# A change to a kernel

A Trainium2 kernel in Tile. Each change is traced through the code before it is run; then its result is given, and at the end why.

## The inputs

From the reference program:

~~~python
kernel_name = 'mk_adj_preln_d2_adj_512_86c548'
def setup_inputs(seed: int = 0):
    np.random.seed(seed)
    _w = jnp.asarray
    def _rec_inputs():
        import jax
        import jax.numpy as jnp
        _gk = jax.random.key(seed)
        x = -0.0003929 + 0.9999 * jax.random.normal(jax.random.fold_in(_gk, 1), (32, 512, 512), jnp.float32)
        _w = (1.0 + jnp.arange(512, dtype=jnp.float32)) ** -0.5
        _w = _w / _w.mean()
        _pij = jnp.clip(0.0078125 * _w[:, None] * _w[None, :], 0.0, 1.0)
        _a = jax.random.uniform(jax.random.fold_in(_gk, 2), (512, 512)) < _pij
        _a = jnp.logical_or(_a, jnp.eye(512, dtype=bool))
        _af = _a.astype(jnp.float32)
        _af = _af * jax.random.uniform(jax.random.fold_in(_gk, 3), (512, 512), jnp.float32, 0.05, 1)
        adj = _af
        return x, adj
    x, adj = _rec_inputs()
    def _L0_gnn_setup():
        import jax, jax.numpy as jnp
        import numpy as np
        B, N, D, O = (8, 4096, 512, 512)
        key = jax.random.key(seed)
        k1, k2, k3, k4 = jax.random.split(key, 4)
        x = jax.random.normal(k1, (B, N, D), dtype=jnp.float32)
        adj = jax.random.uniform(k2, (N, N), dtype=jnp.float32)
        weight = jax.random.normal(k3, (D, O), dtype=jnp.float32) * 0.02
        bias = jax.random.normal(k4, (O,), dtype=jnp.float32) * 0.02
        return {'x': x, 'adj': adj, 'weight': weight, 'bias': bias}
    _L0_gnn_all = _L0_gnn_setup()
    _L0_gnn_in = {k: v for k, v in _L0_gnn_all.items() if k in ('weight', 'bias', )}
    del _L0_gnn_all
    def _L1_gnn_setup():
        import jax, jax.numpy as jnp
        import numpy as np
        B, N, D, H = (4, 2048, 512, 8)
        HD = D // H
        key = jax.random.key(seed)
        ks = jax.random.split(key, 10)
        x = jax.random.normal(ks[0], (B, N, D), dtype=jnp.float32)
        adj = (jax.random.uniform(ks[1], (N, N)) < 0.1).astype(jnp.float32)
        s = 1.0 / np.sqrt(D)
        Wq = jax.random.normal(ks[2], (D, D), dtype=jnp.float32) * s
        Wk = jax.random.normal(ks[3], (D, D), dtype=jnp.float32) * s
        Wv = jax.random.normal(ks[4], (D, D), dtype=jnp.float32) * s
        Wo = jax.random.normal(ks[5], (D, D), dtype=jnp.float32) * s
        bq = jnp.zeros((D,), jnp.float32)
        bk = jnp.zeros((D,), jnp.float32)
        bv = jnp.zeros((D,), jnp.float32)
        bo = jnp.zeros((D,), jnp.float32)
        return {'x': x, 'adj': adj, 'Wq': Wq, 'bq': bq, 'Wk': Wk, 'bk': bk, 'Wv': Wv, 'bv': bv, 'Wo': Wo, 'bo': bo}
    _L1_gnn_all = _L1_gnn_setup()
    _L1_gnn_in = {k: v for k, v in _L1_gnn_all.items() if k in ('Wq', 'bq', 'Wk', 'bk', 'Wv', 'bv', 'Wo', 'bo', )}
    del _L1_gnn_all
    return {
        "x": x,
        "adj": adj,
        "L0_gnn_weight": _L0_gnn_in["weight"],
        "L0_gnn_bias": _L0_gnn_in["bias"],
        "L1_gnn_Wq": _L1_gnn_in["Wq"],
        "L1_gnn_bq": _L1_gnn_in["bq"],
        "L1_gnn_Wk": _L1_gnn_in["Wk"],
        "L1_gnn_bk": _L1_gnn_in["bk"],
        "L1_gnn_Wv": _L1_gnn_in["Wv"],
        "L1_gnn_bv": _L1_gnn_in["bv"],
        "L1_gnn_Wo": _L1_gnn_in["Wo"],
        "L1_gnn_bo": _L1_gnn_in["bo"],
    }
~~~

## The kernel

This version passes the check below.

~~~python
from contextlib import ExitStack
import concourse.bass as bass
import concourse.tile as tile
from concourse import mybir
from concourse.masks import make_identity
from concourse._compat import with_exitstack
F32 = mybir.dt.float32
I32 = mybir.dt.int32
U32 = mybir.dt.uint32
AF = mybir.ActivationFunctionType
ALU = mybir.AluOpType
AX = mybir.AxisListType
PSUM = bass.MemoryType.PSUM
DRAM = bass.MemoryType.DRAM
P = 128
HD = 64
EPS = 1e-5
NEG = 1e9
@with_exitstack
def gnn_two_layers(ctx: ExitStack, tc: tile.TileContext, x, adj, w0, b0, wq, bq, wk, bk, wv, bv, wo, bo, out):
    nc = tc.nc
    B, N, D = x.shape
    C = N // P
    DC = D // P
    keep = ctx.enter_context(tc.tile_pool(name="keep", bufs=1))
    idx = keep.tile([P, C, 8], U32, name="idx")
    flag = keep.tile([1, 1], I32, name="flag")
    adjT = keep.tile([P, C, N], F32, name="adjT")
    ident = keep.tile([P, P], F32, name="ident")
    ones = keep.tile([P, P], F32, name="ones")
    make_identity(nc, ident)
    nc.gpsimd.memset(ones, 1.0)
    with ExitStack() as tmp:
        look = tmp.enter_context(tc.tile_pool(name="look", bufs=1))
        ps_l = tmp.enter_context(tc.tile_pool(name="ps_l", bufs=2, space=PSUM))
        mask = look.tile([P, C, N], F32, name="mask")
        nc.sync.dma_start(mask, adj.rearrange("(c p) m -> p c m", p=P))
        sums = look.tile([P, 4], F32, name="sums")
        for i, (w, v) in enumerate([(wq, bq), (wk, bk)]):
            t = look.tile([P, DC, D], F32, name="wt", bufs=2)
            nc.scalar.dma_start(t, w.rearrange("(c p) o -> p c o", p=P))
            nc.scalar.activation(t, t, AF.Square, accum_out=sums[:, 2 * i:2 * i + 1])
            t = look.tile([P, DC], F32, name="bt", bufs=2)
            nc.gpsimd.dma_start(t, v.rearrange("(c p) -> p c", p=P))
            nc.scalar.activation(t, t, AF.Square, accum_out=sums[:, 2 * i + 1:2 * i + 2])
        for m in range(C):
            pt = ps_l.tile([P, C, P], F32, name="pt")
            for c in range(C):
                nc.tensor.transpose(pt[:, c, :], mask[:, c, m * P:(m + 1) * P], ident)
            nc.scalar.copy(adjT[:, m, :], pt.rearrange("p c q -> p (c q)"))
        top = look.tile([P, C, 8], F32, name="top")
        for c in range(C):
            nc.vector.tensor_scalar(mask[:, c, :], mask[:, c, :], 1.0, NEG, op0=ALU.subtract, op1=ALU.mult)
            nc.vector.max(top[:, c, :], mask[:, c, :])
            nc.vector.max_index(idx[:, c, :], top[:, c, :], mask[:, c, :])
        total = ps_l.tile([P, 4], F32, name="total", bufs=1)
        nc.tensor.matmul(total, ones, sums, start=True, stop=True)
        need = look.tile([P, 1], F32, name="need")
        nc.vector.tensor_reduce(need, total, AX.X, ALU.add)
        nc.vector.tensor_scalar(need, need, 130.0, 1000.0, op0=ALU.mult, op1=ALU.add)
        gap = look.tile([P, C], F32, name="gap")
        nc.vector.tensor_sub(gap, top[:, :, 0], top[:, :, 1])
        least = look.tile([P, 1], F32, name="least")
        nc.vector.tensor_reduce(least, gap, AX.X, ALU.min)
        sure = look.tile([P, 1], F32, name="sure")
        nc.vector.tensor_tensor(sure, least, need, ALU.is_gt)
        count = ps_l.tile([1, 1], F32, name="count", bufs=1)
        nc.tensor.matmul(count, sure, ones[:, 0:1], start=True, stop=True)
        nc.vector.tensor_copy(flag, count)
    single = nc.values_load(flag[0:1, 0:1])
    with tc.If(single > P - 1) as cmp:
        single_path(tc, x, w0, b0, wv, bv, wo, bo, out, adjT, idx, ident, ones)
    with cmp.Else():
        general_path(tc, x, adj, w0, b0, wq, bq, wk, bk, wv, bv, wo, bo, out, adjT, ident)
@with_exitstack
def single_path(ctx: ExitStack, tc: tile.TileContext, x, w0, b0, wv, bv, wo, bo, out, adjT, idx, ident, ones):
    nc = tc.nc
    B, N, D = x.shape
    C, DC = N // P, D // P
    consts = ctx.enter_context(tc.tile_pool(name="consts", bufs=1))
    xpool = ctx.enter_context(tc.tile_pool(name="xpool", bufs=5 * C))
    work = ctx.enter_context(tc.tile_pool(name="work", bufs=2))
    small = ctx.enter_context(tc.tile_pool(name="small", bufs=4))
    ps_m = ctx.enter_context(tc.tile_pool(name="ps_m", bufs=5, space=PSUM))
    ps_t = ctx.enter_context(tc.tile_pool(name="ps_t", bufs=3, space=PSUM))
    dram = ctx.enter_context(tc.tile_pool(name="dram", bufs=3, space=DRAM))
    X, H0, YT, H1, Z = {}, {}, {}, {}, {}
    def load_x(b):
        for c in range(C):
            X[b, c] = xpool.tile([P, D], F32, name="x")
            nc.sync.dma_start(X[b, c], x[b, c * P:(c + 1) * P, :])
    load_x(0)
    w0_s = consts.tile([P, DC, D], F32, name="w0_s")
    nc.sync.dma_start(w0_s, w0.rearrange("(c p) o -> p c o", p=P))
    b0_r = consts.tile([P, D], F32, name="b0_r")
    nc.gpsimd.dma_start(b0_r, bass.AP(tensor=b0.tensor, offset=b0.offset, ap=[[0, P], [1, D]]))
    load_x(1)
    mhalf = consts.tile([P, C], F32, name="mhalf")
    nc.gpsimd.memset(mhalf, -0.5)
    wvo = consts.tile([P, DC, D], F32, name="wvo")
    cvo = consts.tile([P, D], F32, name="cvo")
    def fold_weights():
        with ExitStack() as tmp:
            fold = tmp.enter_context(tc.tile_pool(name="fold", bufs=1))
            wv_s = fold.tile([P, DC, D], F32, name="wv_s")
            nc.scalar.dma_start(wv_s, wv.rearrange("(c p) o -> p c o", p=P))
            wo_s = fold.tile([P, DC, D], F32, name="wo_s")
            nc.scalar.dma_start(wo_s, wo.rearrange("(c p) o -> p c o", p=P))
            bv_c = fold.tile([P, DC], F32, name="bv_c")
            nc.gpsimd.dma_start(bv_c, bv.rearrange("(c p) -> p c", p=P))
            nc.gpsimd.dma_start(cvo, bass.AP(tensor=bo.tensor, offset=bo.offset, ap=[[0, P], [1, D]]))
            wvT = fold.tile([P, DC, D], F32, name="wvT")
            for j in range(DC):
                pt = ps_t.tile([P, DC, P], F32, name="pt")
                for i in range(DC):
                    nc.tensor.transpose(pt[:, i, :], wv_s[:, i, j * P:(j + 1) * P], ident)
                nc.scalar.copy(wvT[:, j, :], pt.rearrange("p c q -> p (c q)"))
            for i in range(DC):
                ps = ps_m.tile([P, D], F32, name="mm")
                for j in range(DC):
                    nc.tensor.matmul(ps, wvT[:, j, i * P:(i + 1) * P], wo_s[:, j, :], start=(j == 0), stop=(j == DC - 1))
                nc.scalar.copy(wvo[:, i, :], ps)
            part = fold.tile([P, D], F32, name="part")
            nc.vector.tensor_scalar_mul(part, wo_s[:, 0, :], bv_c[:, 0:1])
            for j in range(1, DC):
                nc.vector.scalar_tensor_tensor(part, wo_s[:, j, :], bv_c[:, j:j + 1], part, op0=ALU.mult, op1=ALU.add)
            ps = ps_m.tile([P, D], F32, name="mm")
            nc.tensor.matmul(ps, ones, part, start=True, stop=True)
            nc.vector.tensor_add(cvo, ps, cvo)
    def norm_relu(b, dst):
        mv = small.tile([P, C, nc.vector.BN_AGGR_DIM], F32, name="mv")
        for c in range(C):
            st = small.tile([P, nc.vector.BN_STATS_DIM], F32, name="st")
            nc.vector.bn_stats(st, X[b, c])
            nc.vector.bn_aggr(mv[:, c, :], st)
        ve = small.tile([P, C], F32, name="ve")
        nc.vector.tensor_scalar_add(ve, mv[:, :, 1], EPS)
        rstd = small.tile([P, C], F32, name="rstd")
        nc.gpsimd.tensor_tensor(rstd, ve, mhalf, ALU.pow)
        off = small.tile([P, C], F32, name="off")
        nc.vector.scalar_tensor_tensor(off, mv[:, :, 0], -1.0, rstd, op0=ALU.mult, op1=ALU.mult)
        for c in range(C):
            nc.scalar.activation(dst[:, c, :], X[b, c], AF.Relu, bias=off[:, c:c + 1], scale=rstd[:, c:c + 1])
    def ln0(b):
        H0[b] = work.tile([P, C, D], F32, name="h0")
        norm_relu(b, H0[b])
        for c in range(C):
            nc.gpsimd.tensor_add(X[b, c], X[b, c], b0_r)
    def aggregate(b):
        YT[b] = work.tile([P, DC, N], F32, name="yT")
        for d in range(DC):
            ps = ps_m.tile([P, N], F32, name="mm")
            for m in range(C):
                nc.tensor.matmul(ps, H0[b][:, m, d * P:(d + 1) * P], adjT[:, m, :], start=(m == 0), stop=(m == C - 1))
            nc.scalar.copy(YT[b][:, d, :], ps)
    def layer0(b):
        for c in range(C):
            ps = ps_m.tile([P, D], F32, name="mm")
            for d in range(DC):
                nc.tensor.matmul(ps, YT[b][:, d, c * P:(c + 1) * P], w0_s[:, d, :], start=(d == 0), stop=(d == DC - 1))
            nc.vector.tensor_add(X[b, c], ps, X[b, c])
        H1[b] = work.tile([P, C, D], F32, name="h1")
        norm_relu(b, H1[b])
    def layer1(b):
        h1T = work.tile([P, DC, N], F32, name="h1T")
        Z[b] = dram.tile([N, D], F32, name="z")
        for c in range(C):
            pt = ps_t.tile([P, DC, P], F32, name="pt")
            for d in range(DC):
                nc.tensor.transpose(pt[:, d, :], H1[b][:, c, d * P:(d + 1) * P], ident)
            nc.vector.tensor_copy(h1T[:, :, c * P:(c + 1) * P], pt)
        for c in range(C):
            ps = ps_m.tile([P, D], F32, name="mm")
            for d in range(DC):
                nc.tensor.matmul(ps, h1T[:, d, c * P:(c + 1) * P], wvo[:, d, :], start=(d == 0), stop=(d == DC - 1))
            zs = work.tile([P, D], F32, name="zs", bufs=C)
            nc.vector.tensor_add(zs, ps, cvo)
            nc.scalar.dma_start(Z[b][c * P:(c + 1) * P, :], zs)
        for c in range(C):
            nc.gpsimd.indirect_dma_start(
                out=X[b, c], out_offset=None, in_=Z[b],
                in_offset=bass.IndirectOffsetOnAxis(ap=idx[:, c, 0:1], axis=0), compute_op=ALU.add)
            nc.sync.dma_start(out[b, c * P:(c + 1) * P, :], X[b, c])
    ln0(0)
    aggregate(0)
    if B > 1:
        ln0(1)
    for b in range(B):
        if b + 2 < B:
            load_x(b + 2)
        layer0(b)
        if b == 0:
            fold_weights()
        if b + 1 < B:
            aggregate(b + 1)
        if b + 2 < B:
            ln0(b + 2)
        layer1(b)
@with_exitstack
def general_path(ctx: ExitStack, tc: tile.TileContext, x, adj, w0, b0, wq, bq, wk, bk, wv, bv, wo, bo, out, adjT, ident):
    nc = tc.nc
    B, N, D = x.shape
    H = D // HD
    C = N // P
    DC = D // P
    assert N == 512 and D == 512 and DC == H // 2
    consts = ctx.enter_context(tc.tile_pool(name="consts", bufs=1))
    xpool = ctx.enter_context(tc.tile_pool(name="xpool", bufs=3 * C))
    work = ctx.enter_context(tc.tile_pool(name="work", bufs=2))
    small = ctx.enter_context(tc.tile_pool(name="small", bufs=5))
    ps_s = ctx.enter_context(tc.tile_pool(name="ps_s", bufs=4, space=PSUM))
    ps_t = ctx.enter_context(tc.tile_pool(name="ps_t", bufs=2, space=PSUM))
    ps_m = ctx.enter_context(tc.tile_pool(name="ps_m", bufs=2, space=PSUM))
    X = {}
    def load_x(b):
        for c in range(C):
            X[b, c] = xpool.tile([P, D], F32, name="x")
            nc.sync.dma_start(X[b, c], x[b, c * P:(c + 1) * P, :])
    def load_w(w, name):
        t = consts.tile([P, DC, D], F32, name=name)
        nc.sync.dma_start(t, w.rearrange("(c p) o -> p c o", p=P))
        return t
    def load_row(v, name):
        t = consts.tile([P, D], F32, name=name)
        nc.gpsimd.dma_start(t, bass.AP(tensor=v.tensor, offset=v.offset, ap=[[0, P], [1, D]]))
        return t
    def load_col(v, name):
        t = consts.tile([P, DC], F32, name=name)
        nc.gpsimd.dma_start(t, v.rearrange("(c p) -> p c", p=P))
        return t
    load_x(0)
    mask = consts.tile([P, C, N], F32, name="mask")
    nc.scalar.dma_start(mask, adj.rearrange("(c p) m -> p c m", p=P))
    b0_r = load_row(b0, "b0_r")
    w0_s = load_w(w0, "w0_s")
    wq_s, bq_c = load_w(wq, "wq_s"), load_col(bq, "bq_c")
    wk_s, bk_c = load_w(wk, "wk_s"), load_col(bk, "bk_c")
    wv_s, bv_r = load_w(wv, "wv_s"), load_row(bv, "bv_r")
    wo_s, bo_r = load_w(wo, "wo_s"), load_row(bo, "bo_r")
    mhalf = consts.tile([P, 1], F32, name="mhalf")
    nc.gpsimd.memset(mhalf, -0.5)
    for c in range(C):
        nc.vector.tensor_scalar(mask[:, c, :], mask[:, c, :], 1.0, NEG, op0=ALU.subtract, op1=ALU.mult)
    def norm_relu(src, dst):
        st = small.tile([P, nc.vector.BN_STATS_DIM], F32, name="st")
        nc.vector.bn_stats(st, src)
        mv = small.tile([P, nc.vector.BN_AGGR_DIM], F32, name="mv")
        nc.vector.bn_aggr(mv, st)
        ve = small.tile([P, 1], F32, name="ve")
        nc.vector.tensor_scalar_add(ve, mv[:, 1:2], EPS)
        rstd = small.tile([P, 1], F32, name="rstd")
        nc.gpsimd.tensor_tensor(rstd, ve, mhalf, ALU.pow)
        nc.vector.tensor_scalar(dst, src, mv[:, 0:1], 0.0, op0=ALU.subtract, op1=ALU.max)
        nc.scalar.activation(dst, dst, AF.Copy, scale=rstd)
    H0, YT, H1, H1T, Q, K, V, OT = {}, {}, {}, {}, {}, {}, {}, {}
    def ln0(b, c):
        if c == 0:
            H0[b] = work.tile([P, C, D], F32, name="h0", bufs=1)
        norm_relu(X[b, c], H0[b][:, c, :])
        nc.gpsimd.tensor_add(X[b, c], X[b, c], b0_r)
    def aggregate(b, d):
        if d == 0:
            YT[b] = work.tile([P, DC, N], F32, name="yT", tag="yh", bufs=1)
        ps = ps_m.tile([P, N], F32, name="mm")
        for m in range(C):
            nc.tensor.matmul(ps, H0[b][:, m, d * P:(d + 1) * P], adjT[:, m, :], start=(m == 0), stop=(m == C - 1))
        nc.scalar.copy(YT[b][:, d, :], ps)
    def layer0(b, c):
        ps = ps_m.tile([P, D], F32, name="mm")
        for d in range(DC):
            nc.tensor.matmul(ps, YT[b][:, d, c * P:(c + 1) * P], w0_s[:, d, :], start=(d == 0), stop=(d == DC - 1))
        nc.vector.tensor_add(X[b, c], ps, X[b, c])
        H1[b, c] = work.tile([P, D], F32, name="h1", bufs=C)
        norm_relu(X[b, c], H1[b, c])
        nc.gpsimd.tensor_add(X[b, c], X[b, c], bo_r)
    def transpose_h(b, c):
        if c == 0:
            H1T[b] = work.tile([P, DC, N], F32, name="h1T", tag="yh", bufs=1)
        pt = ps_t.tile([P, DC, P], F32, name="pt")
        for d in range(DC):
            nc.tensor.transpose(pt[:, d, :], H1[b, c][:, d * P:(d + 1) * P], ident)
        nc.vector.tensor_copy(H1T[b][:, :, c * P:(c + 1) * P], pt)
    def query(b, o):
        if o == 0:
            Q[b] = work.tile([P, DC, N], F32, name="q")
        ps = ps_m.tile([P, N], F32, name="mm")
        for d in range(DC):
            nc.tensor.matmul(ps, wq_s[:, d, o * P:(o + 1) * P], H1T[b][:, d, :], start=(d == 0), stop=(d == DC - 1))
        nc.vector.tensor_scalar(Q[b][:, o, :], ps, bq_c[:, o:o + 1], HD ** -0.5, op0=ALU.add, op1=ALU.mult)
    def key(b, o):
        if o == 0:
            K[b] = work.tile([P, DC, N], F32, name="k")
        ps = ps_m.tile([P, N], F32, name="mm")
        for d in range(DC):
            nc.tensor.matmul(ps, wk_s[:, d, o * P:(o + 1) * P], H1T[b][:, d, :], start=(d == 0), stop=(d == DC - 1))
        nc.scalar.activation(K[b][:, o, :], ps, AF.Identity, bias=bk_c[:, o:o + 1])
    def value(b, c):
        if c == 0:
            V[b] = work.tile([P, C, D], F32, name="v")
        ps = ps_m.tile([P, D], F32, name="mm")
        for d in range(DC):
            nc.tensor.matmul(ps, H1T[b][:, d, c * P:(c + 1) * P], wv_s[:, d, :], start=(d == 0), stop=(d == DC - 1))
        nc.vector.tensor_add(V[b][:, c, :], ps, bv_r)
    E, PT = {}, {}
    STEPS = C * H // 4
    TILES = [(0, 0), (0, 1), (1, 0), (1, 1)]
    def where(g):
        b, r = divmod(g, STEPS)
        p, r = divmod(r, C // 2)
        return b, p, 2 * r
    def scores(g):
        b, p, c0 = where(g)
        tiles = []
        for dc, s in TILES:
            c, rows = c0 + dc, slice(s * HD, (s + 1) * HD)
            ps = ps_s.tile([P, N], F32, name="s")
            nc.tensor.matmul(ps, Q[b][rows, p, c * P:(c + 1) * P], K[b][rows, p, :], start=True, stop=True)
            tiles.append(ps)
        for (dc, s), ps in zip(TILES, tiles):
            e = work.tile([P, N], F32, name="e", bufs=7)
            nc.vector.tensor_add(e, ps, mask[:, c0 + dc, :])
            nmax = small.tile([P, 1], F32, name="nmax")
            nc.vector.tensor_reduce(nmax, e, AX.X, ALU.max, negate=True)
            rs = small.tile([P, 1], F32, name="rs")
            nc.scalar.activation(e, e, AF.Exp, bias=nmax, accum_out=rs)
            ri = small.tile([P, 1], F32, name="ri")
            nc.vector.reciprocal(ri, rs)
            nc.vector.tensor_scalar_mul(e, e, ri)
            E[g, dc, s] = e
    def transpose_p(g, dc, s):
        b, p, c0 = where(g)
        c = c0 + dc
        if c == 0:
            PT[b, p, s] = work.tile([P, C, N], F32, name="pT", bufs=3)
        e = E.pop((g, dc, s))
        pt = ps_t.tile([P, C, P], F32, name="pt")
        for k in range(C):
            nc.tensor.transpose(pt[:, k, :], e[:, k * P:(k + 1) * P], ident)
        nc.scalar.copy(PT[b, p, s][:, :, c * P:(c + 1) * P], pt)
    def attend(b, p):
        if p == 0:
            OT[b] = work.tile([P, DC, N], F32, name="oT", bufs=1)
        ps = ps_m.tile([P, N], F32, name="mm")
        for k in range(C):
            for s in range(2):
                h = 2 * p + s
                nc.tensor.matmul(ps[s * HD:(s + 1) * HD, :], V[b][:, k, h * HD:(h + 1) * HD], PT[b, p, s][:, k, :],
                                 start=(k == 0), stop=(k == C - 1))
        nc.scalar.copy(OT[b][:, p, :], ps)
    def project(b, c):
        ps = ps_m.tile([P, D], F32, name="mm")
        for d in range(DC):
            nc.tensor.matmul(ps, OT[b][:, d, c * P:(c + 1) * P], wo_s[:, d, :], start=(d == 0), stop=(d == DC - 1))
        nc.vector.tensor_add(X[b, c], ps, X[b, c])
        nc.sync.dma_start(out[b, c * P:(c + 1) * P, :], X[b, c])
    plan = {}
    def at(first, piece, ahead, n=4):
        for i in range(n):
            plan.setdefault(divmod(first + i, 4), []).append((piece, ahead, i))
    at(0, aggregate, 1)
    at(4, project, -1)
    at(8, lambda b, i: load_x(b), 2, n=1)
    at(8, layer0, 1)
    at(14, transpose_h, 1)
    at(18, query, 1)
    at(22, key, 1)
    at(26, value, 1)
    at(20, ln0, 2)
    for c in range(C):
        ln0(0, c)
    if B > 1:
        load_x(1)
    for piece in (aggregate, layer0, transpose_h, query, key, value):
        for i in range(4):
            piece(0, i)
    if B > 1:
        for c in range(C):
            ln0(1, c)
    for g in range(B * STEPS + STEPS):
        b, r = divmod(g, STEPS)
        if b < B:
            scores(g)
        for slot, tile_ in enumerate(TILES):
            done = g - 1
            if 0 <= done < B * STEPS:
                transpose_p(done, *tile_)
            for piece, ahead, i in plan.get((r, slot), ()):
                if (b < B and 0 <= b + ahead < B) or (b == B and ahead == -1):
                    piece(b + ahead, i)
        done = g - 1
        if 0 <= done < B * STEPS and done % (C // 2) == C // 2 - 1:
            attend(*where(done)[:2])
_INS = ["x", "adj", "L0_gnn_weight", "L0_gnn_bias", "L1_gnn_Wq", "L1_gnn_bq", "L1_gnn_Wk", "L1_gnn_bk",
        "L1_gnn_Wv", "L1_gnn_bv", "L1_gnn_Wo", "L1_gnn_bo"]
_OUTS = [((32, 512, 512), "float32")]
def kernel(**inputs):
    import numpy as _np
    import concourse.bacc as _bacc
    import concourse.tile as _tile
    from concourse import mybir as _mybir
    from concourse.bass_utils import run_bass_kernel_spmd as _run
    nc = _bacc.Bacc("TRN2", target_bir_lowering=False, num_devices=1)
    arrays, args = {}, []
    for name in _INS:
        a = _np.ascontiguousarray(inputs[name])
        arrays[f"in_{name}_dram"] = a
        args.append(nc.dram_tensor(f"in_{name}_dram", a.shape, _mybir.dt.from_np(a.dtype), kind="ExternalInput").ap())
    for i, (shape, dtype) in enumerate(_OUTS):
        dt = _mybir.dt.from_np(_np.dtype(dtype))
        args.append(nc.dram_tensor(f"out_{i}_dram", shape, dt, kind="ExternalOutput").ap())
    with _tile.TileContext(nc) as tc:
        gnn_two_layers(tc, *args)
    r = _run(nc, [arrays], core_ids=[0])
    got = tuple(r.results[0][f"out_{i}_dram"] for i in range(len(_OUTS)))
    return got[0]
~~~

## The check

Each version is built for the chip and then run in the instruction-level simulator with its race detector on. The run must end, and the outputs must be finite and agree with the reference within bounds. A version can fail by a data race, a semaphore race, a deadlock, NaN or inf, wrong values, a read of memory that it has not written, or a refusal by the build. The simulator fills memory that was never written with NaN and refuses most reads of bytes that still belong to an earlier tile. Tile gives a tile its slot at its first write; tiles of one tag take their slots in the order in which the code first writes them, while other ready work may be reordered; a deadlock over slots is found when the kernel is built.

## Change 1, to the kernel above

~~~diff
--- before.py
+++ after.py
@@ -77,18 +77,81 @@
     nc = tc.nc
     B, N, D = x.shape
     C, DC = N // P, D // P
+    HALF = N // 2
     consts = ctx.enter_context(tc.tile_pool(name="consts", bufs=1))
-    xpool = ctx.enter_context(tc.tile_pool(name="xpool", bufs=5 * C))
-    work = ctx.enter_context(tc.tile_pool(name="work", bufs=2))
+    xpool = ctx.enter_context(tc.tile_pool(name="xpool", bufs=4))
+    work = ctx.enter_context(tc.tile_pool(name="work", bufs=1))
     small = ctx.enter_context(tc.tile_pool(name="small", bufs=4))
-    ps_m = ctx.enter_context(tc.tile_pool(name="ps_m", bufs=5, space=PSUM))
-    ps_t = ctx.enter_context(tc.tile_pool(name="ps_t", bufs=3, space=PSUM))
+    ps_m = ctx.enter_context(tc.tile_pool(name="ps_m", bufs=6, space=PSUM))
+    ps_t = ctx.enter_context(tc.tile_pool(name="ps_t", bufs=2, space=PSUM))
     dram = ctx.enter_context(tc.tile_pool(name="dram", bufs=3, space=DRAM))
-    X, H0, YT, H1, Z = {}, {}, {}, {}, {}
+    X, H0, H0S, YT, YTS, H1, H1T, H1TS, Z = {}, {}, {}, {}, {}, {}, {}, {}, {}
     def load_x(b):
-        for c in range(C):
-            X[b, c] = xpool.tile([P, D], F32, name="x")
-            nc.sync.dma_start(X[b, c], x[b, c * P:(c + 1) * P, :])
+        X[b] = xpool.tile([P, C, D], F32, name="x")
+        for c in range(C):
+            nc.sync.dma_start(X[b][:, c, :], x[b, c * P:(c + 1) * P, :])
+    def blk(t, chunks, cols):
+        return t[:, 2 * chunks:2 * chunks + 2, cols * HALF:(cols + 1) * HALF]
+    def sums_a(eng, t, name, bufs=1):
+        s = work.tile([P, 4, 2, HALF], F32, name=name, bufs=bufs)
+        a11, a12, a21, a22 = blk(t, 0, 0), blk(t, 1, 0), blk(t, 0, 1), blk(t, 1, 1)
+        eng.tensor_add(s[:, 0], a21, a22)
+        eng.tensor_sub(s[:, 1], s[:, 0], a11)
+        eng.tensor_sub(s[:, 2], a11, a21)
+        eng.tensor_sub(s[:, 3], a12, s[:, 1])
+        return s
+    def sums_b(eng, t, name):
+        s = consts.tile([P, 4, 2, HALF], F32, name=name)
+        b11, b12, b21, b22 = blk(t, 0, 0), blk(t, 0, 1), blk(t, 1, 0), blk(t, 1, 1)
+        eng.tensor_sub(s[:, 0], b12, b11)
+        eng.tensor_sub(s[:, 1], b22, s[:, 0])
+        eng.tensor_sub(s[:, 2], b22, b12)
+        eng.tensor_sub(s[:, 3], b21, s[:, 1])
+        return s
+    def product(a, sa, bt, sb, take):
+        def gemm(bank, lhs, rhs, first):
+            for m in range(2):
+                for k in range(2):
+                    nc.tensor.matmul(bank[:, m, :], lhs[:, k, m * P:(m + 1) * P], rhs[:, k, :],
+                                     start=(first and m == 0 and k == 0), stop=(k == 1), skip_group_check=True)
+        u = ps_m.tile([P, 2, HALF], F32, name="mm")
+        gemm(u, blk(a, 0, 0), blk(bt, 0, 0), True)
+        take("p1", u)
+        yield
+        v = ps_m.tile([P, 2, HALF], F32, name="mm")
+        gemm(v, sa[:, 0], sb[:, 0], True)
+        take("p5", v)
+        yield
+        gemm(u, sa[:, 1], sb[:, 1], False)
+        take("u2", u)
+        yield
+        w = ps_m.tile([P, 2, HALF], F32, name="mm")
+        gemm(w, blk(a, 1, 0), blk(bt, 1, 0), True)
+        take("c11", w)
+        yield
+        gemm(u, sa[:, 2], sb[:, 2], False)
+        take("c22", u)
+        yield
+        gemm(v, sa[:, 3], blk(bt, 1, 1), False)
+        take("c12", v)
+        yield
+        gemm(u, blk(a, 1, 1), sb[:, 3], False)
+        take("c21", u)
+        yield
+    PLACE = {"p1": (0, 0), "p5": (1, 1), "u2": (0, 1), "c11": (0, 0), "c22": (1, 1), "c12": (0, 1), "c21": (1, 0)}
+    def take_new(t):
+        def take(piece, bank):
+            dst = blk(t, *PLACE[piece])
+            if piece in ("c11", "c22", "c12"):
+                nc.vector.tensor_add(dst, bank, dst)
+            else:
+                nc.scalar.copy(dst, bank)
+        return take
+    def take_onto(t):
+        def take(piece, bank):
+            dst = blk(t, *PLACE[piece])
+            nc.vector.tensor_add(dst, bank, dst)
+        return take
     load_x(0)
     w0_s = consts.tile([P, DC, D], F32, name="w0_s")
     nc.sync.dma_start(w0_s, w0.rearrange("(c p) o -> p c o", p=P))
@@ -127,62 +190,64 @@
             ps = ps_m.tile([P, D], F32, name="mm")
             nc.tensor.matmul(ps, ones, part, start=True, stop=True)
             nc.vector.tensor_add(cvo, ps, cvo)
-    def norm_relu(b, dst):
-        mv = small.tile([P, C, nc.vector.BN_AGGR_DIM], F32, name="mv")
-        for c in range(C):
+    def norm_relu(src, dst, chunks):
+        n = len(chunks)
+        mv = small.tile([P, n, nc.vector.BN_AGGR_DIM], F32, name="mv")
+        for i, c in enumerate(chunks):
             st = small.tile([P, nc.vector.BN_STATS_DIM], F32, name="st")
-            nc.vector.bn_stats(st, X[b, c])
-            nc.vector.bn_aggr(mv[:, c, :], st)
-        ve = small.tile([P, C], F32, name="ve")
+            nc.vector.bn_stats(st, src[:, c, :])
+            nc.vector.bn_aggr(mv[:, i, :], st)
+        ve = small.tile([P, n], F32, name="ve")
         nc.vector.tensor_scalar_add(ve, mv[:, :, 1], EPS)
-        rstd = small.tile([P, C], F32, name="rstd")
-        nc.gpsimd.tensor_tensor(rstd, ve, mhalf, ALU.pow)
-        off = small.tile([P, C], F32, name="off")
+        rstd = small.tile([P, n], F32, name="rstd")
+        nc.gpsimd.tensor_tensor(rstd, ve, mhalf[:, 0:n], ALU.pow)
+        off = small.tile([P, n], F32, name="off")
         nc.vector.scalar_tensor_tensor(off, mv[:, :, 0], -1.0, rstd, op0=ALU.mult, op1=ALU.mult)
-        for c in range(C):
-            nc.scalar.activation(dst[:, c, :], X[b, c], AF.Relu, bias=off[:, c:c + 1], scale=rstd[:, c:c + 1])
+        for i, c in enumerate(chunks):
+            nc.scalar.activation(dst[:, c, :], src[:, c, :], AF.Relu, bias=off[:, i:i + 1], scale=rstd[:, i:i + 1])
     def ln0(b):
-        H0[b] = work.tile([P, C, D], F32, name="h0")
-        norm_relu(b, H0[b])
-        for c in range(C):
-            nc.gpsimd.tensor_add(X[b, c], X[b, c], b0_r)
+        H0[b] = work.tile([P, C, D], F32, name="h0", bufs=2)
+        norm_relu(X[b], H0[b], range(C))
+        for c in range(C):
+            nc.gpsimd.tensor_add(X[b][:, c, :], X[b][:, c, :], b0_r)
+        H0S[b] = sums_a(nc.gpsimd, H0[b], "h0s", bufs=2)
     def aggregate(b):
         YT[b] = work.tile([P, DC, N], F32, name="yT")
-        for d in range(DC):
-            ps = ps_m.tile([P, N], F32, name="mm")
-            for m in range(C):
-                nc.tensor.matmul(ps, H0[b][:, m, d * P:(d + 1) * P], adjT[:, m, :], start=(m == 0), stop=(m == C - 1))
-            nc.scalar.copy(YT[b][:, d, :], ps)
+        yield from product(H0[b], H0S[b], adjT, adjT_s, take_new(YT[b]))
+        YTS[b] = sums_a(nc.vector, YT[b], "yTs")
     def layer0(b):
-        for c in range(C):
-            ps = ps_m.tile([P, D], F32, name="mm")
-            for d in range(DC):
-                nc.tensor.matmul(ps, YT[b][:, d, c * P:(c + 1) * P], w0_s[:, d, :], start=(d == 0), stop=(d == DC - 1))
-            nc.vector.tensor_add(X[b, c], ps, X[b, c])
+        for _ in product(YT[b], YTS[b], w0_s, w0_t, take_onto(X[b])):
+            pass
         H1[b] = work.tile([P, C, D], F32, name="h1")
-        norm_relu(b, H1[b])
-    def layer1(b):
-        h1T = work.tile([P, DC, N], F32, name="h1T")
-        Z[b] = dram.tile([N, D], F32, name="z")
+        norm_relu(X[b], H1[b], [0, 1])
+        norm_relu(X[b], H1[b], [2, 3])
+        for c in range(C):
+            nc.gpsimd.tensor_add(X[b][:, c, :], X[b][:, c, :], cvo)
+    def transpose_h(b):
+        H1T[b] = work.tile([P, DC, N], F32, name="h1T")
         for c in range(C):
             pt = ps_t.tile([P, DC, P], F32, name="pt")
             for d in range(DC):
                 nc.tensor.transpose(pt[:, d, :], H1[b][:, c, d * P:(d + 1) * P], ident)
-            nc.vector.tensor_copy(h1T[:, :, c * P:(c + 1) * P], pt)
-        for c in range(C):
-            ps = ps_m.tile([P, D], F32, name="mm")
-            for d in range(DC):
-                nc.tensor.matmul(ps, h1T[:, d, c * P:(c + 1) * P], wvo[:, d, :], start=(d == 0), stop=(d == DC - 1))
-            zs = work.tile([P, D], F32, name="zs", bufs=C)
-            nc.vector.tensor_add(zs, ps, cvo)
-            nc.scalar.dma_start(Z[b][c * P:(c + 1) * P, :], zs)
+            nc.scalar.copy(H1T[b][:, :, c * P:(c + 1) * P], pt)
+        H1TS[b] = sums_a(nc.vector, H1T[b], "h1Ts")
+    def layer1(b):
+        zs = work.tile([P, C, D], F32, name="zs")
+        for _ in product(H1T[b], H1TS[b], wvo, wvo_t, take_new(zs)):
+            pass
+        Z[b] = dram.tile([N, D], F32, name="z")
+        for c in range(C):
+            nc.scalar.dma_start(Z[b][c * P:(c + 1) * P, :], zs[:, c, :])
         for c in range(C):
             nc.gpsimd.indirect_dma_start(
-                out=X[b, c], out_offset=None, in_=Z[b],
+                out=X[b][:, c, :], out_offset=None, in_=Z[b],
                 in_offset=bass.IndirectOffsetOnAxis(ap=idx[:, c, 0:1], axis=0), compute_op=ALU.add)
-            nc.sync.dma_start(out[b, c * P:(c + 1) * P, :], X[b, c])
+            nc.sync.dma_start(out[b, c * P:(c + 1) * P, :], X[b][:, c, :])
+    adjT_s = sums_b(nc.vector, adjT, "adjT_s")
     ln0(0)
-    aggregate(0)
+    w0_t = sums_b(nc.vector, w0_s, "w0_t")
+    for _ in aggregate(0):
+        pass
     if B > 1:
         ln0(1)
     for b in range(B):
@@ -191,8 +256,13 @@
         layer0(b)
         if b == 0:
             fold_weights()
-        if b + 1 < B:
-            aggregate(b + 1)
+            wvo_t = sums_b(nc.vector, wvo, "wvo_t")
+        ahead = aggregate(b + 1) if b + 1 < B else iter(())
+        for _ in range(4):
+            next(ahead, None)
+        transpose_h(b)
+        for _ in ahead:
+            pass
         if b + 2 < B:
             ln0(b + 2)
         layer1(b)
~~~

### Trace

1. Hunks in order.
 - Pools: `xpool` 4 slots of `[P, C, D]`; `work` bufs=1; `ps_m` 6 banks, `ps_t` 2; `load_x` fills one tile per batch.
 - New `blk`, `sums_a`, `sums_b`, `product`, `PLACE`, `take_new`, `take_onto`: a seven-product 2x2 block scheme on tag `mm`, with `start` only on the first matmul of a bank.
 - `norm_relu(src, dst, chunks)`: small tiles of width n; `mhalf[:, 0:n]`.
 - `ln0` adds tag `h0s`; `aggregate` becomes a generator with tag `yTs`; `layer0` uses `product`, then adds `cvo` into X.
 - `transpose_h` is split out, with tags `h1T` and `h1Ts`; `layer1` writes `zs` with no `cvo`.
 - Driver: `adjT_s`, `w0_t`, and `wvo_t` after `fold_weights()`; `aggregate(b + 1)` is interleaved with `transpose_h(b)`.

2. Is the algebra right? The left operand is stored with K in chunks, so `blk(t, 1, 0)` is A12 and `blk(t, 0, 1)` is A21. S1=A21+A22, S2=S1-A11, S3=A11-A21, S4=A12-S2. On the right T1=B12-B11, T2=B22-T1, T3=B22-B12, and slot 3 is B21-T2. Bank u goes P1, P1+S2T2, then +S3T3, then +A22(B21-T2), which is C21. Bank v is S1T1, then +S4B22. C11 = P1+w; C22 = P5+U3; C12 = U2+P5+P3. `PLACE` sends these to (0,0), (1,1), (0,1), (1,0). The four blocks are the true product.

3. Do the takes match? `take_new` copies p1, p5, u2 and c21, one first write per block, and adds c11, c22, c12 afterwards. `take_onto` adds all seven to loaded X. Both give exactly the sums of step 2.

4. PSUM bits: `[P, 2, HALF]` is 2*256*4 = 2048 bytes, one bank. The matmul m=0,k=0 has start and clears the bits of the whole bank. m=0,k=1 accumulates; m=1,k=0 finds bits clear and overwrites; m=1,k=1 accumulates. The Trainium skill's PSUM page gives this idiom for groups on disjoint columns of one bank. Later gemms with `first` False find the bits set and add. Vector and Scalar reads leave the bits alone. The read of u by `take("p1", u)` and the next matmul into u touch the same tile, so the tracked write-after-read orders them. `skip_group_check` is a builder argument whose body is not printed.

5. Slots. X: at trip b=0, X[0], X[1], X[2] are live; at a middle trip b=10, X[12] joins X[10] and X[11] with one spare slot; at b=31 nothing is loaded. YT has one slot: `aggregate(b + 1)` first writes after `layer0(b)` has issued all its reads. `yTs` is rewritten later still. `h0` and `h0s` have two: `ln0(b + 2)` reuses the slot of H0[b], whose last reader was `aggregate(b)`. H1, H1T, h1Ts and zs each have their last reader before the next trip's writer. For tag `mm`, a half-run aggregate holds at most three of six banks while `transpose_h` uses only `ps_t`. No slot cycle appears. The generator's tail, `YTS[b] = ...`, runs when the `for _ in ahead` loop exhausts it.

6. Space per partition. keep: 8192+512+512+128+32 = 9376. consts: five 8192 tiles, 4096 and 32 = 45088. x: 32768. work: ten 8192 slots = 81920. small: about 640. fold: 3*8192+2048+32 = 26656. The sum is 196448 bytes, about 191.8 KiB, against about 208 KiB usable. PSUM is 6+2 = 8 banks. Space holds.

7. Operands: the adds in the takes have one PSUM input and one SBUF input on Vector. The sums on `nc.gpsimd` take only H0, in SBUF. `ve`, `mhalf[:, 0:n]` and `rstd` are all `[P, n]`. The fp32 copies are legal. In `transpose_h`, `pt` and its destination are both `[P, 4, 128]`.

8. Who writes each new name before its first read? `adjT_s` is built from `adjT` before `ln0(0)`. `w0_t` is built from the loaded `w0_s` before `layer0(0)`. `wvo_t` is built after `fold_weights()` and first read in `layer1(0)`. `mhalf` and `b0_r` are written before `ln0(0)`.

9. The read of `cvo` has moved. It used to be read in `layer1`: `nc.vector.tensor_add(zs, ps, cvo)`. Now it is read in `layer0`: `nc.gpsimd.tensor_add(X[b][:, c, :], X[b][:, c, :], cvo)`. Its writers are the bias DMA `nc.gpsimd.dma_start(cvo, bass.AP(tensor=bo.tensor, ...))` and `nc.vector.tensor_add(cvo, ps, cvo)`, both inside `fold_weights`. Trip b=0 of the driver is `load_x(2)`, `layer0(0)`, then `if b == 0: fold_weights()`. Are there earlier writers? `cvo = consts.tile(...)` only makes the tile; no memset or DMA precedes the loop. The four adds of `layer0(0)` therefore read `cvo` before any write in program order.

10. Can scheduling rescue this? Dependencies follow traced order: the later DMA into `cvo` becomes a write after those reads, so it is ordered behind them, not before. No schedule gives the adds defined bytes. From b=1 on, `cvo` is complete and the move is algebraically sound, since every gathered row would have carried the same `cvo`. Batch 0 alone is affected.

11. Does the path run? `single_path` is chosen when every row's gap exceeds `need`. With squared weight sums near 1024, `need` is about 1.34e5, an adj difference near 1.3e-4. With about 2560 nonzeros over 512 rows, roughly 0.4 failing rows are expected, so the single path is likelier than not. It is traced by the build in either case, so the premature read is present there too.

12. Weighing: algebra, accumulation bits, slots and space close. The one fault is certain once the single branch runs: at b=0 GpSimd reads `cvo` unwritten. The forecast is a read of never-written memory, met before the NaN it would put into X[0] reaches `out`. A builder refusal of a tile read before its first write is the lesser alternative.

Verdict before the run: it reads memory that it has not written, or goes out of bounds (chance of passing: 3 in 100).

### Result

The version read memory that it had not written, or went out of bounds.

~~~text
RuntimeError: Attempt to read data for sbuf tensor cvo_187 (id: 28) accessed memory that's potentially conflicting with
  - wt_83 (line 40, id: 15)
~~~

## Trying a fix

Step 9 found it: `cvo_187` (id 28) is the tile that `layer0(0)` reads before `fold_weights()` writes it, and `wt_83` (id 15) is the conflicting tile named. The adds must follow the fold; moving only them keeps the fold's place after `layer0(0)`.

~~~diff
--- before.py
+++ after.py
@@ -222,6 +222,4 @@
         norm_relu(X[b], H1[b], [0, 1])
         norm_relu(X[b], H1[b], [2, 3])
-        for c in range(C):
-            nc.gpsimd.tensor_add(X[b][:, c, :], X[b][:, c, :], cvo)
     def transpose_h(b):
         H1T[b] = work.tile([P, DC, N], F32, name="h1T")
@@ -258,4 +256,6 @@
             fold_weights()
             wvo_t = sums_b(nc.vector, wvo, "wvo_t")
+        for c in range(C):
+            nc.gpsimd.tensor_add(X[b][:, c, :], X[b][:, c, :], cvo)
         ahead = aggregate(b + 1) if b + 1 < B else iter(())
         for _ in range(4):
~~~

In trip 0 both writers of `cvo` now precede its four adds, and in later trips the order stays the same. The adds still follow `norm_relu` and precede the accumulating gather, so each batch gets the bias once. No tile or slot is added. The remaining risk is a fault that the stopped run hid, in the accumulation over shared banks or the rounding of the block scheme; both look sound on paper. Chance of passing: 88 in 100.

The patched version passed the check.

The run confirms that `cvo` is written before its four adds in trip 0, and that the accumulation over shared banks and the rounding, which the forecast left open, pass in the simulator; the patched version was not run on a chip. The patch cures the fault. The head of `layer1` would also be a place for the adds.

## Why change 1 failed

The rule, that most reads of bytes still belonging to an earlier tile are refused, comes from the check's text; the message shows it applied to this read. Before the change the order of the driver protected `cvo`: outside `fold_weights()`, which writes it by DMA before it reads it, only `layer1` read it, and `layer1(0)` follows `fold_weights()`.

By the code a chip would be harmed: all four chunks of batch 0 would take leftover bytes instead of the folded bias, while later batches read a finished `cvo`.

The trace in hindsight. The forecast was right. Step 9 decided it, by setting the moved read in `layer0` against both writers in `fold_weights`, and step 10 rightly closed the hope that scheduling could help. Step 12 is false in one detail: "a read of never-written memory, met before the NaN it would put into X[0]". `cvo` was unwritten, but the message names the bytes as potentially conflicting with `wt_83`, a tile of the `look` pool that a DMA and a Square activation had filled. The failed read of `cvo` shows that the single path, which step 11 called likelier than not, ran. Step 4 left the unprinted body of `skip_group_check` open. The patched version keeps the block scheme, so that doubt is settled for the simulator only.

To carry over. When an add of a folded constant moves from one stage to an earlier one, find the trip in which the constant is first built and check that its writers are traced before the moved read in that trip, not merely in later ones.
